# A change to a kernel

A Trainium2 kernel in Tile for eight cores. Each change is traced through the code before it is run; then its result is given, and at the end why.

## The inputs

From the reference program:

~~~python
kernel_name = 'mk_seq_postln_d1_jaxref_r4_91a93c'
~~~

The reference program's inputs, by name, type and shape, before any split over the cores:

~~~text
L0_attn_x: bfloat16 [16, 512, 256]
L0_attn_Wq: bfloat16 [256, 256]
L0_attn_Wk: bfloat16 [256, 256]
L0_attn_Wv: bfloat16 [256, 256]
L0_attn_gq: bfloat16 [16]
L0_attn_gk: bfloat16 [16]
L0_attn_Wo: bfloat16 [256, 256]
L0_attn_bo: bfloat16 [256]
L0_attn_ln_w: bfloat16 [256]
L0_attn_ln_b: bfloat16 [256]
L0_ffn_ln_gamma: bfloat16 [256]
L0_ffn_ln_beta: bfloat16 [256]
L0_ffn_mu: bfloat16 [256, 16, 16]
L0_ffn_scale: bfloat16 [1]
L0_ffn_w1: bfloat16 [16, 256, 64]
L0_ffn_b1: bfloat16 [16, 64]
L0_ffn_w2: bfloat16 [16, 64, 256]
L0_ffn_b2: bfloat16 [16, 256]
~~~

## The kernel

This version passes the check below. Parts that the changes do not touch are left out, as marked.

~~~python
import contextlib
import numpy as np
import ml_dtypes
from concourse import mybir, bass
from concourse.libnrt import get_dma_mask_from_physical, PhysicalAddress, logical_to_physical_core_id
A = mybir.ActivationFunctionType
O = mybir.AluOpType
X = mybir.AxisListType.X
BF = mybir.dt.bfloat16
F32 = mybir.dt.float32
THRESH = 0.29514
SHARP = 15.0
EPS = 1e-5
def input_shard_spec():
    return {"L0_attn_x": (("core_a", "core_b", "hbm"), None, None)}
T_HI = float(np.float32(THRESH).astype(ml_dtypes.bfloat16))
T_LO = THRESH - T_HI
def _consts():
    p = np.arange(128)
    a = np.zeros((128, 262), np.float32)
    a[:, 0:128] = np.eye(128)
    a[:, 128:256] = (p[:, None] // 16 == p[None, :] // 16)
# ... lines 23 to 36 left out
class Counted:
    def __init__(self, eng):
        self.eng, self.cols = eng, 0
    def matmul(self, out, lhsT, rhs, **kw):
        self.cols += int(np.prod(rhs.shape[1:]))
        return self.eng.matmul(out, lhsT=lhsT, rhs=rhs, **kw)
    def transpose(self, out, in_, ident):
        self.cols += 128
        return self.eng.transpose(out, in_, ident)
def kernel(tc, ins, outs):
    nc = tc.nc
    I = {k.replace("L0_", ""): v for k, v in ins.items()}
    out = outs[0]
    x = I["attn_x"]
    V, S, G = nc.vector, nc.scalar, nc.gpsimd
    T = Counted(nc.tensor)
    ET_ = mybir.EngineType
    with contextlib.ExitStack() as es:
        cp = es.enter_context(tc.tile_pool(name="const", bufs=1))
        wk = es.enter_context(tc.tile_pool(name="work", bufs=2))
        ps = es.enter_context(tc.tile_pool(name="psum", bufs=1, space=bass.MemoryType.PSUM))
        es.enter_context(tc.manual_schedule(engines={ET_.Activation, ET_.PE, ET_.DVE, ET_.Pool}))
        banks = {"sc": [ps.tile([128, 1024], F32, name=f"sc{i}") for i in range(2)],
                 "av": [ps.tile([128, 512], F32, name=f"av{i}") for i in range(2)],
                 "mi": [ps.tile([128, 512], F32, name=f"mi{i}") for i in range(2)]}
        turn = {k: 0 for k in banks}
        def psum(kind, shape, dt):
            t = banks[kind][turn[kind] % 2]
            turn[kind] += 1
            n = int(np.prod(shape[1:]))
            ap = t[:] if dt == F32 else t[:].bitcast(dt)
            ap = ap[0:shape[0], 0:n]
            if len(shape) == 3:
                ap = ap.rearrange("p (a b) -> p a b", a=shape[1])
            elif len(shape) == 4:
                ap = ap.rearrange("p (a b c) -> p a b c", a=shape[1], b=shape[2])
            return ap
        def misc(shape, dt=F32):
            return psum("mi", shape, dt)
        def avt(shape, dt=F32):
            return psum("av", shape, dt)
        def big(shape, dt=F32):
            return psum("sc", shape, dt)
        ca, cb = _consts()
        ctab = nc.inline_tensor(ca)
        ctab2 = nc.inline_tensor(cb)
        xt = [cp.tile([128, 4, 256], BF, name=f"x{b}") for b in range(2)]
        xTt = [cp.tile([128, 2, 512], BF, name=f"xT{b}") for b in range(2)]
        xr = [x[b].rearrange("(c p) d -> p c d", p=128) for b in range(2)]
        ct = cp.tile([128, 262], BF, name="ct")
        cu = cp.tile([128, 768], BF, name="cu")
        wqk = cp.tile([128, 2, 512], BF, name="wqk")
        wv = cp.tile([128, 2, 256], BF, name="wv")
        wo = cp.tile([128, 2, 256], BF, name="wo")
        cols = cp.tile([128, 4], BF, name="cols")
        g16 = cp.tile([16, 2], BF, name="g16")
        nc.sync.dma_start(out=xt[0][:, 0:2, :], in_=xr[0][:, 0:2, :])
        S.dma_start(out=ct[:], in_=ctab[:, :])
        nc.sync.dma_start(out=wqk[:, :, 0:256], in_=I["attn_Wq"].rearrange("(k p) n -> p k n", p=128))
        S.dma_start(out=wqk[:, :, 256:512], in_=I["attn_Wk"].rearrange("(k p) n -> p k n", p=128))
# ... lines 97 to 112 left out
        rows = cp.tile([128, 3, 256], BF, name="rows")
        for i, k in enumerate(("attn_bo", "ffn_ln_gamma", "ffn_ln_beta")):
            nc.sync.dma_start(out=rows[:, i, :], in_=I[k].rearrange("(o d) -> o d", o=1).to_broadcast([128, 256]))
        scl = cp.tile([128, 1], BF, name="scl")
        nc.sync.dma_start(out=scl[:], in_=I["ffn_scale"].rearrange("(o d) -> o d", o=1).to_broadcast([128, 1]))
        mu = cp.tile([128, 2, 256], BF, name="mu")
        nc.sync.dma_start(out=mu[:], in_=I["ffn_mu"].rearrange("(k p) e s -> p k (e s)", p=128))
        w1 = cp.tile([128, 2, 16, 64], BF, name="w1")
        for k in range(2):
            nc.sync.dma_start(out=w1[:, k], in_=I["ffn_w1"].rearrange("e (k p) h -> k p e h", p=128)[k])
        w2 = cp.tile([128, 8, 256], BF, name="w2")
        nc.sync.dma_start(out=w2[:], in_=I["ffn_w2"].rearrange("(q two) h d -> (two h) q d", two=2))
        b1 = cp.tile([8, 128], BF, name="b1")
        nc.sync.dma_start(out=b1[:], in_=I["ffn_b1"].rearrange("(q two) h -> q (two h)", two=2))
        b2 = cp.tile([16, 256], BF, name="b2")
        nc.sync.dma_start(out=b2[:], in_=I["ffn_b2"][:, :])
        ztab = nc.inline_tensor(np.zeros((128, 1024), ml_dtypes.bfloat16))
        every = [cp.tile([128, 7, 1024], BF, name=f"every{b}") for b in range(2)]
# ... lines 131 to 135 left out
        warm = cp.tile([128, 512], BF, name="warm")
        V.memset(warm[:].bitcast(U32), 0)
        ident = ct[:, 0:128]
# ... lines 139 to 141 left out
        epst = cp.tile([128, 1], F32, name="epst")
        V.memset(epst[:], EPS)
        ones = cp.tile([128, 128], BF, name="ones")
        V.memset(ones[:], 1.0)
        mk = cp.tile([128, 6], F32, name="mk")
        V.tensor_copy(mk[:], ct[:, 256:262])
        colf = cp.tile([128, 4], F32, name="colf")
        mhalf = cp.tile([128, 8], F32, name="mhalf")
        G.memset(mhalf[:], -0.5)
        onesf = cp.tile([128, 128], F32, name="onesf")
        G.memset(onesf[:], 1.0)
        vpad, hbd = [], []
        for b in range(2):
            vp = cp.tile([128, 4, 2, 256], BF, name=f"vpad{b}")
            G.memset(vp[:].bitcast(U32), 0)
            vpad.append(vp)
        for b in range(2):
            h_ = cp.tile([128, 8, 32], BF, name=f"hbd{b}")
            G.memset(h_[:].bitcast(U32), 0)
            hbd.append(h_)
        qT = [[cp.tile([128, 2, 512], BF, name=f"qT{b}{p}") for p in range(2)] for b in range(2)]
        kT = [[cp.tile([128, 2, 512], BF, name=f"kT{b}{p}") for p in range(2)] for b in range(2)]
        gs = [cp.tile([128, 2, 512], BF, name=f"gs{b}") for b in range(2)]
        xb = [cp.tile([128, 4, 256], F32, name=f"xb{b}") for b in range(2)]
        gqm = [cp.tile([128, 128], BF, name=f"gqm{p}") for p in range(2)]
        gkm = [cp.tile([128, 8], BF, name=f"gkm{p}") for p in range(2)]
        mus = cp.tile([128, 2, 256], BF, name="mus")
        wvp = cp.tile([128, 2, 256], BF, name="wvp")
# ... lines 170 to 173 left out
        sclf = cp.tile([128, 1], F32, name="sclf")
        st = [dict() for _ in range(2)]
        def newton(dst, src, n, pool=False):
            y = dst
            t = wk.tile([128, n], F32, name=f"nt{n}")
            V.tensor_scalar(y.bitcast(I32), src.bitcast(I32), 1, None, O.arith_shift_right)
            V.tensor_scalar(y.bitcast(I32), y.bitcast(I32), -1, 0x5F3759DF, O.mult, O.add)
            for _ in range(2):
                if pool:
                    G.tensor_tensor(t[:], y, y, O.mult)
                    G.tensor_tensor(t[:], t[:], src, O.mult)
                    G.tensor_scalar(t[:], t[:], -0.5, 1.5, O.mult, O.add)
                    G.tensor_tensor(y, t[:], y, O.mult)
                else:
                    V.tensor_tensor(t[:], y, y, O.mult)
                    V.scalar_tensor_tensor(t[:], t[:], -0.5, src, O.mult, O.mult)
                    V.scalar_tensor_tensor(y, t[:], 1.5, y, O.add, O.mult)
        def h16(ap):
            return ap.rearrange("p (h d) -> p h d", d=16)
        def prologue0():
            stats = cp.tile([128, 4, 6], F32, name="stats0")
            mv = cp.tile([128, 4, 2], F32, name="mv0")
            lv = cp.tile([128, 4], F32, name="lv0")
            rs = cp.tile([128, 4], F32, name="rs0")
            xh = wk.tile([128, 4, 256], BF, name="xh0", tag="t_xh", bufs=1)
            xnT = wk.tile([128, 2, 512], BF, name="xnT0", tag="t_xnT", bufs=1)
            sq = wk.tile([128, 4, 512], F32, name="sq0", tag="t_sq", bufs=1)
            ss = cp.tile([128, 128], F32, name="ss0")
            rn = cp.tile([128, 128], F32, name="rn0")
            qkh = wk.tile([128, 4, 512], BF, name="qkh0", tag="t_qkh", bufs=1)
            pqs = []
            def lnorm(h):
                for c in (2 * h, 2 * h + 1):
                    V.bn_stats(stats[:, c, :], xt[0][:, c, :])
                    V.bn_aggr(mv[:, c, :], stats[:, c, :])
                s2 = slice(2 * h, 2 * h + 2)
                S.activation(lv[:, s2], mv[:, s2, 1], A.Ln, bias=epst[:])
                S.activation(rs[:, s2], lv[:, s2], A.Exp, scale=-0.5)
                if h == 0:
                    V.tensor_copy(colf[:], cols[:])
            def project(h):
# ... lines 215 to 225 left out
                for ci in range(2):
                    c = 2 * h + ci
                    pq = (avt if h == 0 else misc)([128, 512])
                    for k in range(2):
                        T.matmul(pq[:], lhsT=xnT[:, k, c * 128:(c + 1) * 128], rhs=wqk[:, k, :], start=k == 0, stop=k == 1)
                    S.activation(sq[:, c, :], pq[:], A.Square)
                    pqs.append(pq)
            def norm():
                def red(c):
                    V.tensor_reduce(ss[:, c * 32:(c + 1) * 32], h16(sq[:, c, :]), X, O.add)
                def rsq(h):
                    sl = slice(64 * h, 64 * h + 64)
                    V.tensor_scalar_max(ss[:, sl], ss[:, sl], 1e-24)
                    S.activation(rn[:, sl], ss[:, sl], A.Ln)
                    S.activation(rn[:, sl], rn[:, sl], A.Exp, scale=-0.5)
                red(0)
                red(1)
                rsq(0)
                red(2)
                mul(0)
                red(3)
                rsq(1)
                S.preload_act_table(A.Sigmoid)
            def mul(h):
                for ci in range(2):
                    c = 2 * h + ci
                    V.tensor_tensor(h16(qkh[:, c, :]), h16(pqs[2 * h + ci][:]),
                                    rn[:, c * 32:(c + 1) * 32].unsqueeze(2).to_broadcast([128, 32, 16]), O.mult)
            def back(h):
                new = big if h == 0 else misc
                tg = []
                for g in range(2):
                    tq = new([128, 2, 256], BF)
                    tg.append(tq)
                    for w in range(2):
                        for ci in range(2):
                            T.transpose(tq[:, w, ci * 128:(ci + 1) * 128], qkh[:, 2 * h + ci, w * 256 + g * 128:w * 256 + (g + 1) * 128], ident)
                yield
                for g in range(2):
                    for p in range(2):
                        dk = kT[0][p][:, g, h * 256:(h + 1) * 256]
                        V.tensor_scalar(dk, tg[g][:, 1, :], mk[:, p:p + 1], mk[:, 4 + p:5 + p], O.mult, O.add)
                    for p in range(2):
                        dq = qT[0][p][:, g, h * 256:(h + 1) * 256]
                        if h == 0 and g == 0:
                            S.activation(dq, tg[g][:, 0, :], A.Identity, scale=mk[:, p:p + 1], bias=mk[:, 2 + p:3 + p])
                        else:
                            V.tensor_scalar(dq, tg[g][:, 0, :], mk[:, p:p + 1], mk[:, 2 + p:3 + p], O.mult, O.add)
                    yield
            return lnorm, project, norm, mul, back
        def gate_consts():
            pg = avt([128, 2])
            T.matmul(pg[:], lhsT=cu[0:16, 512:640], rhs=g16[:], start=True, stop=True)
            yield
            gc = cp.tile([128, 2], F32, name="gc")
            V.tensor_copy(gc[:], pg[:])
            for p in range(2):
                gm = cp.tile([128, 2], F32, name=f"gm{p}")
                V.tensor_scalar(gm[:], gc[:], mk[:, p:p + 1], None, O.mult)
                V.tensor_scalar(gqm[p][:], cu[:, 640:768], gm[:, 0:1], None, O.mult)
                V.tensor_scalar(gkm[p][:], cu[:, 640:768].rearrange("p (h d) -> p h d", d=16)[:, :, 0], gm[:, 1:2], None, O.mult)
        def values(b):
            for c2 in range(2):
                pg = misc([128, 2, 2, 8])
                for c in range(2):
                    cc = c2 * 2 + c
                    for g in range(2):
                        for p in range(2):
                            T.matmul(pg[:, c, g, :], lhsT=kT[b][p][:, g, cc * 128:(cc + 1) * 128], rhs=gkm[p][:], start=p == 0, stop=p == 1)
                pv = misc([128, 2, 256])
                for c in range(2):
                    cc = c2 * 2 + c
                    for k in range(2):
                        T.matmul(pv[:, c, :], lhsT=xTt[b][:, k, cc * 128:(cc + 1) * 128], rhs=wvp[:, k, :], start=k == 0, stop=k == 1)
                gk = wk.tile([128, 2, 16], F32, name="gk")
                V.tensor_copy(gk[:], pg.rearrange("p c g h -> p c (g h)"))
                for q in range(2):
                    dst = vpad[b][:, c2 * 2:c2 * 2 + 2, q, :].rearrange("p c (h q d) -> p c h q d", q=2, d=16)[:, :, :, q, :]
                    sv = pv.rearrange("p c (h q d) -> p c h q d", q=2, d=16)[:, :, :, q, :]
                    sg = gk[:].rearrange("p c (h q) -> p c h q", q=2)[:, :, :, q].unsqueeze(3).to_broadcast([128, 2, 8, 16])
                    V.tensor_tensor(dst, sv, sg, O.mult)
                yield
        def gates(b):
            for g in range(2):
                pg = misc([128, 512])
                for p in range(2):
                    T.matmul(pg[:], lhsT=gqm[p][:], rhs=qT[b][p][:, g, :], start=p == 0, stop=p == 1)
                V.tensor_copy(gs[b][:, g, :], pg[:])
                yield
        def resid(b):
            for c in range(4):
                G.tensor_tensor(xb[b][:, c, :], xt[b][:, c, :], rows[:, 0, :], O.add)
                yield
        def prologue1():
            b = 1
            stats = cp.tile([128, 4, 6], F32, name="stats1")
            mv = cp.tile([128, 4, 2], F32, name="mv1")
            ve = cp.tile([128, 4], F32, name="ve1")
            rs = cp.tile([128, 4], F32, name="rs1")
            xh = wk.tile([128, 4, 256], BF, name="xh1", tag="t_xh", bufs=1)
            xhT = cp.tile([128, 4, 2, 128], BF, name="xhT1")
            xnT = wk.tile([128, 2, 512], BF, name="xnT1", tag="t_xnT", bufs=1)
            for c in range(4):
                V.bn_stats(stats[:, c, :], xt[b][:, c, :])
                V.bn_aggr(mv[:, c, :], stats[:, c, :])
                if c == 1:
                    yield
            V.tensor_scalar(ve[:], mv[:, :, 1], EPS, None, O.add)
            G.tensor_tensor(rs[:], ve[:], mhalf[:, 0:4], O.pow)
            yield
            for c in range(4):
                (V if c < 2 else G).tensor_scalar(xh[:, c, :], xt[b][:, c, :], mv[:, c, 0:1], rs[:, c:c + 1], O.subtract, O.mult)
            nc.sync.dma_start_transpose(out=xhT[:].rearrange("p c k t -> p (c k) t"), in_=xh[:].rearrange("p c d -> p (c d)"))
            yield
            for k in range(2):
                V.tensor_scalar(xnT[:, k, :].rearrange("p (c t) -> p c t", c=4), xhT[:, :, k, :], colf[:, k:k + 1], colf[:, 2 + k:3 + k], O.mult, O.add)
            yield
            ss = cp.tile([128, 128], F32, name="ss1")
            rn = cp.tile([128, 128], F32, name="rn1")
            qr = wk.tile([128, 4, 512], F32, name="qr1", tag="t_sq", bufs=1)
            qkh = wk.tile([128, 4, 512], BF, name="qkh1", tag="t_qkh", bufs=1)
            qkT = cp.tile([128, 4, 4, 128], BF, name="qkT1")
            sqs = {}
            def red(c):
                V.tensor_reduce(ss[:, c * 32:(c + 1) * 32], h16(sqs[c][:]), X, O.add)
            def norm_h():
                V.tensor_scalar_max(ss[:], ss[:], 1e-24)
                newton(rn[:], ss[:], 128)
            def mul_h(h):
                for c in (2 * h, 2 * h + 1):
                    V.tensor_tensor(h16(qkh[:, c, :]), h16(qr[:, c, :]),
                                    rn[:, c * 32:(c + 1) * 32].unsqueeze(2).to_broadcast([128, 32, 16]), O.mult)
                cs = slice(2 * h, 2 * h + 2)
                nc.sync.dma_start_transpose(out=qkT[:, cs].rearrange("p c k t -> p (c k) t"), in_=qkh[:, cs, :].rearrange("p c d -> p (c d)"))
            def split_h(h):
                cs = slice(2 * h, 2 * h + 2)
                for p in range(2):
                    for (dst, off, cc) in ((kT, 2, 4), (qT, 0, 2)):
                        V.tensor_scalar(dst[b][p][:, :, 256 * h:256 * h + 256].rearrange("p g (c t) -> p c g t", c=2), qkT[:, cs, off:off + 2, :], mk[:, p:p + 1], mk[:, cc + p:cc + p + 1], O.mult, O.add)
            for c in range(4):
                pq = misc([128, 512])
                for k in range(2):
                    T.matmul(pq[:], lhsT=xnT[:, k, c * 128:(c + 1) * 128], rhs=wqk[:, k, :], start=k == 0, stop=k == 1)
                if c > 0:
                    red(c - 1)
                V.tensor_copy(qr[:, c, :], pq[:])
                sqs[c] = wk.tile([128, 512], BF, name="sq1")
                G.tensor_tensor(sqs[c][:], qr[:, c, :], qr[:, c, :], O.mult)
                yield
            red(3)
# ... lines 376 to 386 left out
        def scores(b, th, g, s, jp):
            t0 = th * 256
            sc = big([128, 2, 2, 256])
            for par in range(2):
                for jj in range(2):
                    j = jp * 2 + jj
                    T.matmul(sc[:, jj, par, :], lhsT=kT[b][par][32 * j:32 * j + 32, g, s * 128:(s + 1) * 128],
                             rhs=qT[b][par][32 * j:32 * j + 32, g, t0:t0 + 256], start=True, stop=True, tile_position=(32 * j, 0))
            rt = wk.tile([128, 2, 2, 256], BF, name="rt", tag="rt", bufs=14)
            S.activation(rt[:], sc[:], A.Sigmoid, scale=SHARP)
            return rt
        def gather(b, th, g, s, jp, rt):
            key = (b, th, g)
            if key not in avs:
                avs[key] = [avt([128, 512]), 0]
            av, n = avs[key]
            av = av[:, 0:256]
            for jj in range(2):
                for par in range(2):
                    c = 2 * jj + par
                    T.matmul(av[32 * c:32 * c + 32, :], lhsT=vpad[b][:, s, jp, g * 128 + 32 * c:g * 128 + 32 * c + 32],
                             rhs=rt[:, jj, par, :], start=n == 0, stop=n == 7, tile_position=(0, 32 * c))
            avs[key][1] = n + 1
            if n == 7:
                if g == 0:
                    st[b][f"coll{th}"] = cp.tile([128, 2, 256], BF, name=f"coll{b}{th}")
                V.tensor_tensor(st[b][f"coll{th}"][:, g, :], av[:], gs[b][:, g, th * 256:th * 256 + 256], O.mult)
        def post(b, th, tail=False):
            d = st[b]
            if th == 0:
                d["x1"] = cp.tile([128, 4, 256], F32, name=f"x1{b}")
                d["xn"] = cp.tile([128, 4, 256], BF, name=f"xn{b}")
                d["xuT"] = cp.tile([128, 2, 512], BF, name=f"xuT{b}")
            coll = d[f"coll{th}"]
            xu = wk.tile([128, 2, 256], BF, name="xu")
            py = misc([128, 2, 256])
            for cc in range(2):
                for g in range(2):
                    T.matmul(py[:, cc, :], lhsT=coll[:, g, cc * 128:(cc + 1) * 128], rhs=wo[:, g, :], start=g == 0, stop=g == 1)
            yield
            z = wk.tile([128, 2, 256], F32, name="z")
            stt = wk.tile([128, 2, 6], F32, name="stt")
            mv = wk.tile([128, 2, 2], F32, name="mvz")
            vv = wk.tile([128, 2, 2], F32, name="vv")
            rr = wk.tile([128, 2, 2], F32, name="rr")
            for cc in range(2):
                V.tensor_tensor(z[:, cc, :], py[:, cc, :], xb[b][:, th * 2 + cc, :], O.add)
                V.bn_stats(stt[:, cc, :], z[:, cc, :])
                V.bn_aggr(mv[:, cc, :], stt[:, cc, :])
            V.tensor_scalar(vv[:, :, 0], mv[:, :, 1], EPS, None, O.add)
            V.tensor_scalar(vv[:, :, 1], mv[:, :, 1], 1.0 + EPS, EPS * EPS, O.mult, O.add)
            G.tensor_tensor(rr[:], vv[:], mhalf[:, 0:4].rearrange("p (a b) -> p a b", a=2), O.pow)
            yield
            xg = wk.tile([128, 2, 256], F32, name="xg", bufs=1)
            sq = wk.tile([128, 2], F32, name="sqs")
            rn = wk.tile([128, 2], F32, name="rn2")
            for cc in range(2):
                V.scalar_tensor_tensor(xg[:, cc, :], z[:, cc, :], mv[:, cc, 0:1], rows[:, 1, :], O.subtract, O.mult)
            for cc in range(2):
                c = th * 2 + cc
                xn = d["xn"][:, c, :]
                V.scalar_tensor_tensor(xn, xg[:, cc, :], rr[:, cc, 1:2], rows[:, 2, :], O.mult, O.add)
                junk = wk.tile([128, 256], BF, name="junk")
                if tail:
                    S.activation(junk[:], xn, A.Square, accum_out=sq[:, cc:cc + 1])
                else:
                    V.scalar_tensor_tensor(junk[:], xn, 1.0, xn, O.mult, O.mult, accum_out=sq[:, cc:cc + 1])
            V.tensor_scalar_max(sq[:], sq[:], 1e-24)
            G.tensor_tensor(rn[:], sq[:], mhalf[:, 0:2], O.pow)
            yield
            for cc in range(2):
                c = th * 2 + cc
                V.tensor_scalar(xu[:, cc, :], d["xn"][:, c, :], rn[:, cc:cc + 1], None, O.mult)
                if not tail:
                    G.tensor_scalar(d["x1"][:, c, :], z[:, cc, :], mv[:, cc, 0:1], rr[:, cc, 0:1], O.subtract, O.mult)
            d["xu"] = xu
            if tail:
                nb = wk.tile([128, 2], F32, name="nb")
                V.scalar_tensor_tensor(nb[:], mv[:, :, 0], -1.0, rr[:, :, 0], O.mult, O.mult)
                yield
                for cc in range(2):
                    S.activation(d["x1"][:, th * 2 + cc, :], z[:, cc, :], A.Identity, scale=rr[:, cc, 0:1], bias=nb[:, cc:cc + 1])
            yield
        def post_t(b, th, dma=False):
            d = st[b]
            xu = d["xu"]
            if not dma:
                tp = misc([128, 2, 256], BF)
                for k in range(2):
                    for cc in range(2):
                        T.transpose(tp[:, k, cc * 128:(cc + 1) * 128], xu[:, cc, k * 128:(k + 1) * 128], ident)
                V.tensor_copy(d["xuT"][:, :, th * 256:th * 256 + 256], tp[:])
            else:
                for cc in range(2):
                    c = th * 2 + cc
                    nc.sync.dma_start_transpose(out=d["xuT"][:, :, c * 128:(c + 1) * 128], in_=xu[:, cc, :])
        def prep_mu():
            V.tensor_copy(sclf[:], scl[:])
            m2 = wk.tile([128, 2, 256], BF, name="m2")
            G.tensor_tensor(m2[:], mu[:], mu[:], O.mult)
            yield
            pn = misc([128, 2])
            for sh in range(2):
                for k in range(2):
                    T.matmul(pn[:, sh:sh + 1], lhsT=m2[:, k, sh * 128:(sh + 1) * 128], rhs=ones[:, 0:1], start=k == 0, stop=k == 1)
            nm = wk.tile([128, 2], F32, name="nm")
            V.tensor_scalar_max(nm[:], pn[:], 1e-24)
            rm = wk.tile([128, 2], F32, name="rm")
            G.tensor_tensor(rm[:], nm[:], mhalf[:, 0:2], O.pow)
            yield
            V.tensor_scalar(rm[:], rm[:], sclf[:], None, O.mult)
            dg = wk.tile([128, 2, 128], F32, name="dgm")
            for sh in range(2):
                V.tensor_scalar(dg[:, sh, :], ident, rm[:, sh:sh + 1], None, O.mult)
            yield
            pr = misc([128, 256])
            for sh in range(2):
                T.matmul(pr[:, sh * 128:(sh + 1) * 128], lhsT=onesf[:], rhs=dg[:, sh, :], start=True, stop=True)
            for k in range(2):
                V.tensor_tensor(mus[:, k, :], mu[:, k, :], pr[:], O.mult)
            yield
        def logT(dst, b, sh, stop=True):
            for k in range(2):
                T.matmul(dst, lhsT=mus[:, k, sh * 128:(sh + 1) * 128], rhs=st[b]["xuT"][:, k, :], start=k == 0, stop=stop and k == 1)
        def ffn_a(b, tail=False):
            d = st[b]
            xuT = d["xuT"]
            nr = wk.tile([128, 4], F32, name="nr")
            d["dr"] = dr = wk.tile([128, 4, 128], BF, name="dr")
            d["ncx"] = ncx = wk.tile([128, 2], F32, name="ncx")
            if tail:
                d["LT"] = LT = big([128, 2, 512])
                for sh in range(2):
                    logT(LT[:, sh, :], b, sh)
                V.tensor_reduce(ncx[:], LT[:], X, O.max, negate=True)
            else:
                for sh in range(2):
                    LT = misc([128, 512])
                    logT(LT[:], b, sh)
                    V.tensor_reduce(ncx[:, sh:sh + 1], LT[:], X, O.max, negate=True)
                    yield
            for c2 in range(2):
                L = misc([128, 2, 256])
                for c in range(2):
                    for k in range(2):
                        T.matmul(L[:, c, :], lhsT=xuT[:, k, (c2 * 2 + c) * 128:(c2 * 2 + c + 1) * 128], rhs=mus[:, k, :], start=k == 0, stop=k == 1)
                V.tensor_reduce(nr[:, c2 * 2:c2 * 2 + 2], L[:], X, O.max, negate=True)
                for c in range(2):
                    V.tensor_scalar(dr[:, c2 * 2 + c, :], ident, nr[:, c2 * 2 + c:c2 * 2 + c + 1], None, O.mult)
                yield
        def exp_mm(b, tail=False):
            d = st[b]
            if tail:
                LT = [d["LT"][:, 0, :], d["LT"][:, 1, :]]
            else:
                LT = []
# ... lines 543 to 551 left out
        def exps(b):
            d = st[b]
            LT, L2 = d["LTs"], d["L2"]
            d["ET"] = wk.tile([128, 2, 512], BF, name="ET", bufs=1)
            d["CT"] = wk.tile([128, 2, 512], BF, name="CT", bufs=1)
            d["den"] = wk.tile([128, 2], F32, name="den")
            S.preload_act_table(A.Exp)
            for sh in range(2):
                S.activation(d["ET"][:, sh, :], LT[sh], A.Exp, bias=d["ncx"][:, sh:sh + 1], accum_out=d["den"][:, sh:sh + 1])
            S.activation(d["CT"][:], L2[:], A.Exp)
            S.preload_act_table(A.Sigmoid)
        def ffn_b(b, tail=False):
            d = st[b]
            ET, CT, den, xn = d["ET"], d["CT"], d["den"], d["xn"]
            rd = wk.tile([128, 2], F32, name="rd")
            E = wk.tile([128, 2, 4, 128], BF, name="E", bufs=1)
            V.reciprocal(rd[:], den[:])
            for sh in range(2):
                V.tensor_scalar(ET[:, sh, :], ET[:, sh, :], rd[:, sh:sh + 1], None, O.mult)
                if tail:
                    te = misc([128, 4, 128], BF)
                    for c in range(4):
                        T.transpose(te[:, c, :], ET[:, sh, c * 128:(c + 1) * 128], ident)
                    if sh == 0:
                        V.tensor_copy(E[:, sh], te[:])
                    else:
                        S.copy(E[:, sh], te[:])
            if not tail:
                nc.sync.dma_start_transpose(out=E[:].rearrange("p a c t -> p (a c) t"), in_=ET[:].rearrange("p a n -> p (a n)"))
            yield
            sT = wk.tile([128, 2, 256], BF, name="sT")
            for k in range(2):
                pst = misc([128, 256])
                for c in range(4):
                    T.matmul(pst[:].rearrange("p (a s) -> p a s", a=2), lhsT=xn[:, c, k * 128:(k + 1) * 128], rhs=E[:, :, c, :], start=c == 0, stop=c == 3)
                if tail and k == 1:
                    S.copy(sT[:, k, :], pst[:])
                else:
                    V.tensor_copy(sT[:, k, :], pst[:])
            yield
            hp = misc([128, 8, 32])
            T.matmul(hp[:].rearrange("p a b -> p (a b)"), lhsT=b1[:], rhs=sel8, start=True, stop=False, skip_group_check=True)
            for q in range(8):
                for k in range(2):
                    T.matmul(hp[:, q, :], lhsT=w1[:, k, 2 * q:2 * q + 2, :].rearrange("p a b -> p (a b)"), rhs=sT[:, k, 32 * q:32 * q + 32], start=False, stop=k == 1, skip_group_check=True)
            d["hp"] = hp
            cs = misc([128, 4])
            for c in range(4):
                for sh in range(2):
                    T.matmul(cs[:, c:c + 1], lhsT=CT[:, sh, c * 128:(c + 1) * 128], rhs=ones[:, 0:1], start=sh == 0, stop=sh == 1)
            d["rc"] = wk.tile([128, 4], F32, name="rc")
            V.reciprocal(d["rc"][:], cs[:])
            yield
        def erf(b):
            d = st[b]
            d["er"] = wk.tile([128, 8, 32], F32, name="er")
            S.activation(d["er"][:], d["hp"][:], A.Erf, scale=float(1.0 / np.sqrt(2.0)))
        def ffn_c(b, tail=False):
            d = st[b]
            er, hp, CT, rc, x1 = d["er"], d["hp"], d["CT"], d["rc"], d["x1"]
            for i in range(2):
                V.scalar_tensor_tensor(hbd[b][64 * i:64 * i + 64, :, 16 * i:16 * i + 16], er[64 * i:64 * i + 64, :, 16 * i:16 * i + 16], 1.0,
                                       hp[64 * i:64 * i + 64, :, 16 * i:16 * i + 16], O.add, O.mult)
            yield
            so = misc([128, 2, 256])
            for sh in range(2):
                T.matmul(so[:, sh, :], lhsT=sel16[:, sh * 128:(sh + 1) * 128], rhs=b2[:], start=sh == 0, stop=False, skip_group_check=True)
            for q in range(8):
                r = 32 * (q % 4)
                T.matmul(so[r:r + 32, q // 4, :], lhsT=hbd[b][:, q, :], rhs=w2[:, q, :], start=False, stop=True, skip_group_check=True, tile_position=(0, r))
            sos = wk.tile([128, 2, 256], BF, name="sos")
            V.tensor_scalar(sos[:], so[:], 0.5, None, O.mult)
            yield
            d["fin"] = fin = cp.tile([128, 4, 256], BF, name=f"fin{b}")
            for h in range(2):
                po = misc([128, 2, 256])
                for ci in range(2):
                    c = 2 * h + ci
                    for sh in range(2):
                        T.matmul(po[:, ci, :], lhsT=CT[:, sh, c * 128:(c + 1) * 128], rhs=sos[:, sh, :], start=sh == 0, stop=sh == 1)
                z = wk.tile([128, 2, 256], F32, name="z2")
                stt = wk.tile([128, 2, 6], F32, name="stt2")
                mv = wk.tile([128, 2, 2], F32, name="mvz2")
                vv = wk.tile([128, 2], F32, name="vv2")
                rr = wk.tile([128, 2], F32, name="rr2")
                for ci in range(2):
                    c = 2 * h + ci
                    V.scalar_tensor_tensor(z[:, ci, :], po[:, ci, :], rc[:, c:c + 1], x1[:, c, :], O.mult, O.add)
                    V.bn_stats(stt[:, ci, :], z[:, ci, :])
                    V.bn_aggr(mv[:, ci, :], stt[:, ci, :])
                V.tensor_scalar(vv[:], mv[:, :, 1], EPS, None, O.add)
                G.tensor_tensor(rr[:], vv[:], mhalf[:, 0:2], O.pow)
                yield
                for ci in range(2):
                    V.tensor_scalar(fin[:, 2 * h + ci, :], z[:, ci, :], mv[:, ci, 0:1], rr[:, ci:ci + 1], O.subtract, O.mult)
        def send(cc_, b, slot, c0, c1):
            fin = st[b]["fin"]
            for arm in tc.SwitchCoreId([ET_.Pool], n=128):
                r = arm.logical % 8
                if r == 0:
                    if slot == 0:
                        cc_.wait_entry_barrier(synchronizes=[every[b][:]])
                    cc_.wait_inc(cc_.sems[slot], 80, acquire=[every[b][:, :, c0 * 256:c1 * 256]])
                    continue
                dst = PhysicalAddress.from_phys(logical_to_physical_core_id(arm.logical - r))
                m = get_dma_mask_from_physical(int(arm) % 128, dst.phys)
                cc_.remote_dma(every[b][:, r - 1, c0 * 256:c1 * 256], fin[:, c0:c1, :].rearrange("p c d -> p (c d)"),
                               remote_sem=cc_.sems[slot], pid=dst.pnc, routing_id=dst.rid, dma_engine_mask=m)
        def store(b, c0, c1):
            fin = st[b]["fin"]
            nc.sync.dma_start(out=out[b].rearrange("(c p) d -> p c d", p=128)[:, c0:c1, :], in_=fin[:, c0:c1, :])
            for r in range(1, 8):
                nc.sync.dma_start(out=out[2 * r + b].rearrange("(c p) d -> p c d", p=128)[:, c0:c1, :],
                                  in_=every[b][:, r - 1, c0 * 256:c1 * 256].rearrange("p (c d) -> p c d", d=256))
        def run(gen):
            for _ in gen:
                pass
        def nx(gen):
            next(gen, None)
        wp = big([128, 2, 512])
        def heat(n):
            for i in range(n):
                T.matmul(wp[:, i % 2, :], lhsT=warm[:, 0:128], rhs=warm[:], start=True, stop=True)
        heat(11)
        lnorm, project, norm, mul, back = prologue0()
# ... lines 677 to 682 left out
        for b in range(2):
            order += [(b, 0, g, s, jp) for g in range(2) for s in range(2) for jp in range(2)]
            order += [(b, 0, g, s, jp) for g in range(2) for s in range(2, 4) for jp in range(2)]
            order += [(b, 1, g, s, jp) for g in range(2) for s in range(4) for jp in range(2)]
        rts, done = {}, [0]
        def sc_(i):
            if i < 64:
                rts[i] = scores(*order[i])
        def av_(hi):
            while done[0] < min(hi, 64):
                gather(*order[done[0]], rts.pop(done[0]))
                done[0] += 1
        def spin(n, dst):
            for _ in range(n):
                nc.tensor.matmul(dst, lhsT=warm[:, 0:128], rhs=warm[:, 0:256], start=False, stop=True, skip_group_check=True)
        def idle_av():
            if done[0] < 64:
                key = order[done[0]][:3]
                bank = avs[key][0] if key in avs else banks["av"][turn["av"] % 2][:]
            else:
                bank = banks["av"][turn["av"] % 2][:]
            return bank[:, 256:512]
        heat(6)
        norm()
        b0 = back(0)
        nx(b0)
        gcs = gate_consts()
        nx(gcs)
        nx(b0)
        spin(5, banks["av"][1][:, 256:512])
        sc_(0)
        nx(b0)
        plan = {}
        def at(slot, fn, *args):
            plan.setdefault(slot, []).append((fn, args))
        def seq(gen, *slots):
            for i in slots:
                at(i, nx, gen)
        at(0, mul, 1)
        p1 = prologue1()
        seq(p1, 1, 2, 5, 10, 11, 13, 15, 17, 19, 20, 21, 24, 25)
        seq(back(1), 3, 3, 4)
        seq(gcs, 4)
        v0, v1 = values(0), values(1)
        seq(v0, 6, 8)
        seq(resid(0), 6, 7, 8, 9)
        seq(gates(0), 9, 10)
        seq(resid(1), 22, 23, 24, 25)
        pm = prep_mu()
        seq(pm, 12, 14, 16, 18)
        po = {(b, th): post(b, th, (b, th) == (1, 1)) for b in range(2) for th in range(2)}
        seq(po[0, 0], 22, 23, 26, 28)
        at(28, post_t, 0, 0, True)
        seq(v1, 30, 32)
        seq(gates(1), 33, 34)
        seq(po[0, 1], 36, 37, 39, 41)
        at(42, post_t, 0, 1)
        fa = [ffn_a(0), ffn_a(1, True)]
        fb = [ffn_b(0), ffn_b(1, True)]
        fc = [ffn_c(0), ffn_c(1, True)]
        seq(fa[0], 44, 45, 46, 47)
        at(49, exp_mm, 0)
        at(49, exps, 0)
        seq(fb[0], 50, 53, 55)
        at(56, erf, 0)
        seq(po[1, 0], 51, 52, 54, 57)
        at(58, post_t, 1, 0, True)
        seq(fc[0], 57, 58, 60, 62, 63)
        cum = 0
        for i in range(64):
            sc_(i + 1)
            T.cols, n0 = 0, done[0]
            for fn, args in plan.get(i, []):
                fn(*args)
            bg = T.cols
            if i >= 8 and i % 2 == 0:
                av_(min(i, 4 * (i - 7)))
            cum += 256 + bg + 256 * (done[0] - n0) - 860
            if cum < 0:
                n = -(-(-cum) // 256)
                spin(n, idle_av())
                cum += 256 * n
            cum = min(cum, 256)
        with tc.collective(replica_groups=[list(range(8))], shared_outs=[every[0][:]], sems=1) as cc_:
            send(cc_, 0, 0, 0, 4)
        store(0, 0, 4)
        av_(64)
        nx(po[1, 1])
        nx(po[1, 1])
        nx(po[1, 1])
        nx(po[1, 1])
        post_t(1, 1)
        run(po[1, 1])
        run(fa[1])
        exp_mm(1, True)
        exps(1)
        run(fb[1])
        erf(1)
        run(fc[1])
        with tc.collective(replica_groups=[list(range(8))], shared_outs=[every[1][:]], sems=2, stream="late") as cc_:
            send(cc_, 1, 0, 0, 2)
# ... lines 784 to 787 left out
~~~

## The check

Each version is built for the chip and then run in the instruction-level simulator with its race detector on. The run must end, and the outputs must be finite and agree with the reference within bounds. A version can fail by a data race, a semaphore race, a deadlock, NaN or inf, wrong values, a read of memory that it has not written, or a refusal by the build. The simulator fills memory that was never written with NaN and refuses most reads of bytes that still belong to an earlier tile. Tile gives a tile its slot at its first write; tiles of one tag take their slots in the order in which the code first writes them, while other ready work may be reordered; a deadlock over slots is found when the kernel is built.

## Change 1, to the kernel above

~~~diff
--- before.py
+++ after.py
@@ -60,8 +60,17 @@
                  "av": [ps.tile([128, 512], F32, name=f"av{i}") for i in range(2)],
                  "mi": [ps.tile([128, 512], F32, name=f"mi{i}") for i in range(2)]}
         turn = {k: 0 for k in banks}
+        held = {}
+        def hold(ap):
+            held["last"] = held["mi"]
+            return ap
+        def release():
+            held["last"] = None
         def psum(kind, shape, dt):
+            if kind == "mi" and held.get("last") == turn[kind] % 2:
+                turn[kind] += 1
             t = banks[kind][turn[kind] % 2]
+            held[kind] = turn[kind] % 2
             turn[kind] += 1
             n = int(np.prod(shape[1:]))
             ap = t[:] if dt == F32 else t[:].bitcast(dt)
@@ -162,7 +171,6 @@
         qT = [[cp.tile([128, 2, 512], BF, name=f"qT{b}{p}") for p in range(2)] for b in range(2)]
         kT = [[cp.tile([128, 2, 512], BF, name=f"kT{b}{p}") for p in range(2)] for b in range(2)]
         gs = [cp.tile([128, 2, 512], BF, name=f"gs{b}") for b in range(2)]
-        xb = [cp.tile([128, 4, 256], F32, name=f"xb{b}") for b in range(2)]
         gqm = [cp.tile([128, 128], BF, name=f"gqm{p}") for p in range(2)]
         gkm = [cp.tile([128, 8], BF, name=f"gkm{p}") for p in range(2)]
         mus = cp.tile([128, 2, 256], BF, name="mus")
@@ -244,8 +252,10 @@
                 red(2)
                 mul(0)
                 red(3)
+                yield
                 rsq(1)
                 S.preload_act_table(A.Sigmoid)
+                yield
             def mul(h):
                 for ci in range(2):
                     c = 2 * h + ci
@@ -312,10 +322,6 @@
                     T.matmul(pg[:], lhsT=gqm[p][:], rhs=qT[b][p][:, g, :], start=p == 0, stop=p == 1)
                 V.tensor_copy(gs[b][:, g, :], pg[:])
                 yield
-        def resid(b):
-            for c in range(4):
-                G.tensor_tensor(xb[b][:, c, :], xt[b][:, c, :], rows[:, 0, :], O.add)
-                yield
         def prologue1():
             b = 1
             stats = cp.tile([128, 4, 6], F32, name="stats1")
@@ -334,11 +340,11 @@
             G.tensor_tensor(rs[:], ve[:], mhalf[:, 0:4], O.pow)
             yield
             for c in range(4):
-                (V if c < 2 else G).tensor_scalar(xh[:, c, :], xt[b][:, c, :], mv[:, c, 0:1], rs[:, c:c + 1], O.subtract, O.mult)
+                V.tensor_scalar(xh[:, c, :], xt[b][:, c, :], mv[:, c, 0:1], rs[:, c:c + 1], O.subtract, O.mult)
             nc.sync.dma_start_transpose(out=xhT[:].rearrange("p c k t -> p (c k) t"), in_=xh[:].rearrange("p c d -> p (c d)"))
             yield
             for k in range(2):
-                V.tensor_scalar(xnT[:, k, :].rearrange("p (c t) -> p c t", c=4), xhT[:, :, k, :], colf[:, k:k + 1], colf[:, 2 + k:3 + k], O.mult, O.add)
+                (V if k == 0 else G).tensor_scalar(xnT[:, k, :].rearrange("p (c t) -> p c t", c=4), xhT[:, :, k, :], colf[:, k:k + 1], colf[:, 2 + k:3 + k], O.mult, O.add)
             yield
             ss = cp.tile([128, 128], F32, name="ss1")
             rn = cp.tile([128, 128], F32, name="rn1")
@@ -353,7 +359,7 @@
                 newton(rn[:], ss[:], 128)
             def mul_h(h):
                 for c in (2 * h, 2 * h + 1):
-                    V.tensor_tensor(h16(qkh[:, c, :]), h16(qr[:, c, :]),
+                    (V if c % 2 == 0 else G).tensor_tensor(h16(qkh[:, c, :]), h16(qr[:, c, :]),
                                     rn[:, c * 32:(c + 1) * 32].unsqueeze(2).to_broadcast([128, 32, 16]), O.mult)
                 cs = slice(2 * h, 2 * h + 2)
                 nc.sync.dma_start_transpose(out=qkT[:, cs].rearrange("p c k t -> p (c k) t"), in_=qkh[:, cs, :].rearrange("p c d -> p (c d)"))
@@ -361,7 +367,7 @@
                 cs = slice(2 * h, 2 * h + 2)
                 for p in range(2):
                     for (dst, off, cc) in ((kT, 2, 4), (qT, 0, 2)):
-                        V.tensor_scalar(dst[b][p][:, :, 256 * h:256 * h + 256].rearrange("p g (c t) -> p c g t", c=2), qkT[:, cs, off:off + 2, :], mk[:, p:p + 1], mk[:, cc + p:cc + p + 1], O.mult, O.add)
+                        (V if p == 0 else G).tensor_scalar(dst[b][p][:, :, 256 * h:256 * h + 256].rearrange("p g (c t) -> p c g t", c=2), qkT[:, cs, off:off + 2, :], mk[:, p:p + 1], mk[:, cc + p:cc + p + 1], O.mult, O.add)
             for c in range(4):
                 pq = misc([128, 512])
                 for k in range(2):
@@ -417,55 +423,72 @@
                 d["x1"] = cp.tile([128, 4, 256], F32, name=f"x1{b}")
                 d["xn"] = cp.tile([128, 4, 256], BF, name=f"xn{b}")
                 d["xuT"] = cp.tile([128, 2, 512], BF, name=f"xuT{b}")
+            xu = wk.tile([128, 2, 256], BF, name="xu")
+            assert held.get('last') is None
+            py = hold(misc([128, 2, 256]))
+            for cc in range(2):
+                T.matmul(py[:, cc, :], lhsT=ident, rhs=xt[b][:, th * 2 + cc, :], start=cc == 0, stop=False, skip_group_check=True)
+                T.matmul(py[:, cc, :], lhsT=ones[0:1, :], rhs=rows[0:1, 0, :], start=False, stop=False, skip_group_check=True)
+            if tail:
+                yield
             coll = d[f"coll{th}"]
-            xu = wk.tile([128, 2, 256], BF, name="xu")
-            py = misc([128, 2, 256])
-            for cc in range(2):
-                for g in range(2):
-                    T.matmul(py[:, cc, :], lhsT=coll[:, g, cc * 128:(cc + 1) * 128], rhs=wo[:, g, :], start=g == 0, stop=g == 1)
-            yield
-            z = wk.tile([128, 2, 256], F32, name="z")
+            for g in range(2):
+                for cc in range(2):
+                    T.matmul(py[:, cc, :], lhsT=coll[:, g, cc * 128:(cc + 1) * 128], rhs=wo[:, g, :], start=False, stop=g == 1, skip_group_check=True)
+            yield
             stt = wk.tile([128, 2, 6], F32, name="stt")
             mv = wk.tile([128, 2, 2], F32, name="mvz")
             vv = wk.tile([128, 2, 2], F32, name="vv")
             rr = wk.tile([128, 2, 2], F32, name="rr")
+            sn = wk.tile([128, 2], F32, name="sn")
             for cc in range(2):
-                V.tensor_tensor(z[:, cc, :], py[:, cc, :], xb[b][:, th * 2 + cc, :], O.add)
-                V.bn_stats(stt[:, cc, :], z[:, cc, :])
+                V.bn_stats(stt[:, cc, :], py[:, cc, :])
+            for cc in range(2):
                 V.bn_aggr(mv[:, cc, :], stt[:, cc, :])
             V.tensor_scalar(vv[:, :, 0], mv[:, :, 1], EPS, None, O.add)
             V.tensor_scalar(vv[:, :, 1], mv[:, :, 1], 1.0 + EPS, EPS * EPS, O.mult, O.add)
             G.tensor_tensor(rr[:], vv[:], mhalf[:, 0:4].rearrange("p (a b) -> p a b", a=2), O.pow)
+            if not tail:
+                G.tensor_tensor(sn[:], vv[:, :, 0], rr[:, :, 0], O.mult)
+                G.tensor_tensor(sn[:], sn[:], rr[:, :, 1], O.mult)
             yield
             xg = wk.tile([128, 2, 256], F32, name="xg", bufs=1)
             sq = wk.tile([128, 2], F32, name="sqs")
             rn = wk.tile([128, 2], F32, name="rn2")
             for cc in range(2):
-                V.scalar_tensor_tensor(xg[:, cc, :], z[:, cc, :], mv[:, cc, 0:1], rows[:, 1, :], O.subtract, O.mult)
+                if tail:
+                    V.scalar_tensor_tensor(xg[:, cc, :], py[:, cc, :], mv[:, cc, 0:1], rows[:, 1, :], O.subtract, O.mult)
+                else:
+                    x1 = d["x1"][:, th * 2 + cc, :]
+                    V.tensor_scalar(x1, py[:, cc, :], mv[:, cc, 0:1], rr[:, cc, 0:1], O.subtract, O.mult)
+                    G.tensor_tensor(xg[:, cc, :], x1, rows[:, 1, :], O.mult)
+            if not tail:
+                release()
+                yield
             for cc in range(2):
-                c = th * 2 + cc
-                xn = d["xn"][:, c, :]
-                V.scalar_tensor_tensor(xn, xg[:, cc, :], rr[:, cc, 1:2], rows[:, 2, :], O.mult, O.add)
-                junk = wk.tile([128, 256], BF, name="junk")
+                xn = d["xn"][:, th * 2 + cc, :]
+                V.scalar_tensor_tensor(xn, xg[:, cc, :], rr[:, cc, 1:2] if tail else sn[:, cc:cc + 1], rows[:, 2, :], O.mult, O.add)
                 if tail:
+                    junk = wk.tile([128, 256], BF, name="junk")
                     S.activation(junk[:], xn, A.Square, accum_out=sq[:, cc:cc + 1])
-                else:
+            if not tail:
+                for cc in range(2):
+                    xn = d["xn"][:, th * 2 + cc, :]
+                    junk = wk.tile([128, 256], BF, name="junk")
                     V.scalar_tensor_tensor(junk[:], xn, 1.0, xn, O.mult, O.mult, accum_out=sq[:, cc:cc + 1])
             V.tensor_scalar_max(sq[:], sq[:], 1e-24)
             G.tensor_tensor(rn[:], sq[:], mhalf[:, 0:2], O.pow)
             yield
             for cc in range(2):
-                c = th * 2 + cc
-                V.tensor_scalar(xu[:, cc, :], d["xn"][:, c, :], rn[:, cc:cc + 1], None, O.mult)
-                if not tail:
-                    G.tensor_scalar(d["x1"][:, c, :], z[:, cc, :], mv[:, cc, 0:1], rr[:, cc, 0:1], O.subtract, O.mult)
+                V.tensor_scalar(xu[:, cc, :], d["xn"][:, th * 2 + cc, :], rn[:, cc:cc + 1], None, O.mult)
             d["xu"] = xu
             if tail:
                 nb = wk.tile([128, 2], F32, name="nb")
                 V.scalar_tensor_tensor(nb[:], mv[:, :, 0], -1.0, rr[:, :, 0], O.mult, O.mult)
                 yield
                 for cc in range(2):
-                    S.activation(d["x1"][:, th * 2 + cc, :], z[:, cc, :], A.Identity, scale=rr[:, cc, 0:1], bias=nb[:, cc:cc + 1])
+                    S.activation(d["x1"][:, th * 2 + cc, :], py[:, cc, :], A.Identity, scale=rr[:, cc, 0:1], bias=nb[:, cc:cc + 1])
+                release()
             yield
         def post_t(b, th, dma=False):
             d = st[b]
@@ -580,16 +603,17 @@
                 nc.sync.dma_start_transpose(out=E[:].rearrange("p a c t -> p (a c) t"), in_=ET[:].rearrange("p a n -> p (a n)"))
             yield
             sT = wk.tile([128, 2, 256], BF, name="sT")
+            pst = misc([128, 2, 256])
             for k in range(2):
-                pst = misc([128, 256])
                 for c in range(4):
-                    T.matmul(pst[:].rearrange("p (a s) -> p a s", a=2), lhsT=xn[:, c, k * 128:(k + 1) * 128], rhs=E[:, :, c, :], start=c == 0, stop=c == 3)
+                    T.matmul(pst[:, k, :].rearrange("p (a s) -> p a s", a=2), lhsT=xn[:, c, k * 128:(k + 1) * 128], rhs=E[:, :, c, :], start=c == 0, stop=c == 3)
                 if tail and k == 1:
-                    S.copy(sT[:, k, :], pst[:])
+                    S.copy(sT[:, k, :], pst[:, k, :])
                 else:
-                    V.tensor_copy(sT[:, k, :], pst[:])
-            yield
-            hp = misc([128, 8, 32])
+                    V.tensor_copy(sT[:, k, :], pst[:, k, :])
+            yield
+            assert held.get('last') is None
+            hp = hold(misc([128, 8, 32]))
             T.matmul(hp[:].rearrange("p a b -> p (a b)"), lhsT=b1[:], rhs=sel8, start=True, stop=False, skip_group_check=True)
             for q in range(8):
                 for k in range(2):
@@ -612,6 +636,7 @@
             for i in range(2):
                 V.scalar_tensor_tensor(hbd[b][64 * i:64 * i + 64, :, 16 * i:16 * i + 16], er[64 * i:64 * i + 64, :, 16 * i:16 * i + 16], 1.0,
                                        hp[64 * i:64 * i + 64, :, 16 * i:16 * i + 16], O.add, O.mult)
+            release()
             yield
             so = misc([128, 2, 256])
             for sh in range(2):
@@ -702,16 +727,19 @@
             else:
                 bank = banks["av"][turn["av"] % 2][:]
             return bank[:, 256:512]
-        heat(6)
-        norm()
+        heat(5)
+        nrm = norm()
+        nx(nrm)
         b0 = back(0)
         nx(b0)
         gcs = gate_consts()
         nx(gcs)
         nx(b0)
-        spin(5, banks["av"][1][:, 256:512])
+        nx(nrm)
+        spin(7, banks["av"][1][:, 256:512])
         sc_(0)
         nx(b0)
+        spin(7, banks["av"][1][:, 256:512])
         plan = {}
         def at(slot, fn, *args):
             plan.setdefault(slot, []).append((fn, args))
@@ -720,34 +748,34 @@
                 at(i, nx, gen)
         at(0, mul, 1)
         p1 = prologue1()
-        seq(p1, 1, 2, 5, 10, 11, 13, 15, 17, 19, 20, 21, 24, 25)
-        seq(back(1), 3, 3, 4)
-        seq(gcs, 4)
+        seq(p1, 1, 2)
+        seq(gcs, 3)
+        seq(p1, 4, 8, 9, 10, 11, 12, 14, 15, 16, 20, 21)
+        seq(back(1), 3, 4, 5)
         v0, v1 = values(0), values(1)
-        seq(v0, 6, 8)
-        seq(resid(0), 6, 7, 8, 9)
-        seq(gates(0), 9, 10)
-        seq(resid(1), 22, 23, 24, 25)
+        seq(v0, 6, 7)
+        seq(gates(0), 13, 14)
         pm = prep_mu()
-        seq(pm, 12, 14, 16, 18)
+        seq(pm, 15, 17, 18, 19)
         po = {(b, th): post(b, th, (b, th) == (1, 1)) for b in range(2) for th in range(2)}
-        seq(po[0, 0], 22, 23, 26, 28)
-        at(28, post_t, 0, 0, True)
-        seq(v1, 30, 32)
-        seq(gates(1), 33, 34)
-        seq(po[0, 1], 36, 37, 39, 41)
+        seq(po[0, 0], 20, 21, 23, 24, 26)
+        at(26, post_t, 0, 0, True)
+        seq(v1, 24, 25)
+        seq(gates(1), 27, 28)
+        seq(po[0, 1], 35, 36, 37, 39, 41)
         at(42, post_t, 0, 1)
         fa = [ffn_a(0), ffn_a(1, True)]
         fb = [ffn_b(0), ffn_b(1, True)]
         fc = [ffn_c(0), ffn_c(1, True)]
-        seq(fa[0], 44, 45, 46, 47)
-        at(49, exp_mm, 0)
-        at(49, exps, 0)
-        seq(fb[0], 50, 53, 55)
-        at(56, erf, 0)
-        seq(po[1, 0], 51, 52, 54, 57)
-        at(58, post_t, 1, 0, True)
-        seq(fc[0], 57, 58, 60, 62, 63)
+        seq(fa[0], 43, 44, 45, 46)
+        at(48, exp_mm, 0)
+        at(48, exps, 0)
+        seq(fb[0], 49, 52)
+        seq(po[1, 0], 51, 52, 53, 54, 56)
+        seq(fb[0], 54)
+        at(55, erf, 0)
+        at(56, post_t, 1, 0, True)
+        seq(fc[0], 56, 57, 59, 61, 62)
         cum = 0
         for i in range(64):
             sc_(i + 1)
@@ -757,7 +785,7 @@
             bg = T.cols
             if i >= 8 and i % 2 == 0:
                 av_(min(i, 4 * (i - 7)))
-            cum += 256 + bg + 256 * (done[0] - n0) - 860
+            cum += 256 + bg + 256 * (done[0] - n0) - 880
             if cum < 0:
                 n = -(-(-cum) // 256)
                 spin(n, idle_av())
@@ -766,11 +794,10 @@
         with tc.collective(replica_groups=[list(range(8))], shared_outs=[every[0][:]], sems=1) as cc_:
             send(cc_, 0, 0, 0, 4)
         store(0, 0, 4)
+        nx(po[1, 1])
         av_(64)
-        nx(po[1, 1])
-        nx(po[1, 1])
-        nx(po[1, 1])
-        nx(po[1, 1])
+        for _ in range(4):
+            nx(po[1, 1])
         post_t(1, 1)
         run(po[1, 1])
         run(fa[1])
~~~

### Trace

1. Hunks in order.
- `psum`: adds `held`, `hold`, `release`; while a hold stands, kind "mi" skips the held bank.
- Tile `xb` and generator `resid` go.
- `norm` becomes a generator of two yields.
- `prologue1`: some work on `xh`, `xnT`, `qkh` and the split changes between V and G.
- `post`: residual and bias enter PSUM by matmul; `z` goes; `py` is held; `sn` is new; there is one more step.
- `ffn_b`: `pst` is one [128,2,256] bank use; `hp` is held; `ffn_c` releases it.
- Startup: different heat and spin counts, `nrm` advanced twice.
- Plan: nearly all slots move, including `gates(0)` from 9, 10 to 13, 14.
- Loop constant 860 becomes 880; one `nx(po[1, 1])` goes before `av_(64)`.

2. Bank rotation. `held.get("last")` is None at first, and `None == 0` is false, so nothing skips. With bank 0 held, `turn` even is bumped to odd, giving bank 1; `turn` odd gives bank 1 directly. The held bank is never handed out. During a hold every "mi" request gets the same other bank, so can code needing two live "mi" banks run inside a hold? `values` does: `pg` is read by `V.tensor_copy(gk[:], ...)` after `pv` is written. Hold spans follow from the plan.
- `po[0,0]` holds at 20 and releases in its third step at 23. `v0` is at 6, 7 and `v1` at 24, 25, outside it.
- `po[0,1]` holds 35 to 37; nothing needing two "mi" banks is planned there.
- `po[1,0]` holds 51 to 53; `fb[0]` step two is at 52. The old `pst` used two allocations; now it is one, and each half has its own columns.
- `hp` is held at 54. In slot 54 `po[1,0]` was registered first and had already released at 53, so the assert holds. `fc[0]` releases at 56.
- `po[1,1]` starts after the loop with nothing held, and releases in `run(po[1, 1])`, before `fb[1]` asserts.
The hold scheme closes.

3. Accumulation in `py`. The first matmul has `start=cc == 0`, true for cc 0: the Trainium skill (PSUM) says this clears bits over the whole 2 KiB bank and the quadrants written. For cc 1, columns 256 to 511 have clear bits, so its `start=False` overwrites. Later matmuls add, and none has a start. The sum is x plus bias plus projection, equal to the old `z`. The operand `ones[0:1, :]` is [1,128] against `rows[0:1, 0, :]` [1,256]; contraction is 1 and the output is [128,256]. Legal.

4. `pst`: k=0 ends its group before k=1 starts with a bit clear. The clear leaves data intact. The copy of half 0 and the matmul into half 1 touch one bank on different engines; Tile orders same-bank pairs within a tensor. Closed.

5. `sn`. `rr0 = vv0^-0.5`, so `vv0*rr0*rr1 = rr1/rr0`. `xg = (z-m)*rr0*gamma`, times `sn` gives `(z-m)*rr1*gamma`. This matches the former expression. The operands of the new G work here are `vv`, `rr`, `sn`, `x1`, `rows`, `xg`: all SBUF, so the ban on GpSimd touching PSUM is kept. The moved G work in `prologue1` reads `xhT`, `colf`, `qr`, `rn`, `qkT`, `mk`: also SBUF. Parts of `prologue1` are left out and are not guessed at.

6. `norm`: the first `nx` reaches `mul(0)` and `red(3)`; `back(0)` needs only `mul(0)`. The second `nx(nrm)` runs `rsq(1)` before slot 0's `mul(1)`. `sc_(0)` follows the second `nx(b0)`, which writes g=0 of kT and qT. Closed.

7. `back(1)` at 3, 4, 5: kT h=1 is complete at 5. `sc_(8)`, the first with s=2, is issued in slot 7. `values(0)` at 6 and 7 writes `vpad[0]`; the first gather is in slot 8. Closed.

8. `gates(0)` is a producer moved later: `seq(gates(0), 13, 14)`. Who reads `gs[0]`, and when? `gather` has, at n == 7, `V.tensor_tensor(st[b][f"coll{th}"][:, g, :], av[:], gs[b][:, g, th * 256:...], O.mult)`. Order for b=0, th=0:
- indices 0 to 3: g=0, s 0 and 1; n = 0 to 3 for key (0,0,0);
- indices 4 to 7: g=1;
- indices 8 to 11: g=0, s 2 and 3; n = 4 to 7;
- indices 12 to 15: g=1.
So index 11 reads `gs[0][:, 0, 0:256]`. The start of `order` is in left-out lines, but the printed loop appends 32 entries per b and all users bound the list at 64, so it begins empty.

9. When is index 11 gathered? The call is `if i >= 8 and i % 2 == 0: av_(min(i, 4 * (i - 7)))`.
- i=8: min(8,4)=4, indices 0 to 3.
- i=10: min(10,12)=10, indices 4 to 9.
- i=12: min(12,20)=12, indices 10 and 11.
Thus the multiply is issued in slot 12. The only writer of `gs[0][:, 0, :]` is `V.tensor_copy(gs[b][:, g, :], pg[:])` in `gates(0)`, first step in slot 13. No memset covers `gs`. Before the change it was slot 9, ahead of the read.

10. Could the order be repaired by scheduling? Both reader and writer are on V, traced read first, and DVE is in `manual_schedule`'s engines. A dependency from tracing would be write-after-read, keeping the write later. The read therefore meets a tile with no earlier write. The g=1 read is index 15, in slot 16, after slot 14; it is fine.

11. Remaining places. `coll0` for `po[0,0]` at 20: 18 gathers done by slot 18. `po[0,1]` at 35 needs 32, done at 32. `po[1,0]` at 51 needs 48, done at 48. `gates(1)` at 27, 28 precedes index 43. `prep_mu` at 15 to 19 precedes `ffn_a` at 43. `po[1,1]` gets one plus four steps, reaching `d["xu"]` before `post_t(1, 1)`. The tail's first step does not read `coll1`, as its fetch follows the added yield. All close.

12. Weighing: one certain fault, on every schedule: `gs[0][:, 0, 0:256]` is read in slot 12, before its first write in slot 13. A never-written tile holds NaN in the simulator, and the read itself is the first thing met. The build might object to a read with no earlier write, a lesser possibility. The forecast is a read of unwritten memory.

Verdict before the run: it reads memory that it has not written, or goes out of bounds (chance of passing: 3 in 100).

### Result

The version read memory that it had not written, or went out of bounds.

~~~text
concourse.bass_interp.WorkerFailure: Worker process crashed during simulation: 1 (exit code 1), 2 (exit code 1), 3 (exit code 1), 4 (exit code 1), 5 (exit code 1), 6 (exit code 1), 7 (exit code 1), 8 (exit code 1)
Worker 1 raised RuntimeError: Attempt to read data for sbuf tensor gs0_210 (id: 45) accessed memory that's uninitialized
(The other workers' errors are in this exception's `raised`, and on stderr.)
~~~

## Trying a fix

Steps 8 to 10 found this fault: `gs0_210` in the message is `gs[0]`, which index 11 multiplies in slot 12 while `gates(0)` first writes it in slot 13. A repair must place both `gates` steps after slot 5 and before slot 12.

~~~diff
--- before.py
+++ after.py
@@ -755,5 +755,5 @@
         v0, v1 = values(0), values(1)
         seq(v0, 6, 7)
-        seq(gates(0), 13, 14)
+        seq(gates(0), 9, 10)
         pm = prep_mu()
         seq(pm, 15, 17, 18, 19)
~~~

Slots 9 and 10 follow `gcs` at 3 and `back(1)` at 5, so `gqm` and `qT[0]` are written, and they precede the multiply in slot 12. They share slots with `prologue1`, but each step finishes with its own bank before the next request, and no hold stands then. The bank count by slot 15 is unchanged; only spin counts shift. A second fault hidden by the first, perhaps touching left-out lines, is the remaining risk, and looks small. Chance of passing: 88 in 100.

The patched version passed the check.

The patched version passed, so the fault is cured with no added wait, though it was not run on a chip. It takes back one rescheduling, `gates(0)` at 13, 14. "must place both `gates` steps after slot 5 and before slot 12" is too strict: planned functions precede `av_`, so slot 12 serves g=0. The g=1 step may wait until slot 16, and slot 5 works too, since `back(1)` is registered first. "only spin counts shift" is not exact either: the two `gates(0)` requests now fall between those of `prologue1`, so the second `pq` of `prologue1` and the g=0 `pg` each get the other "mi" bank.

## Why change 1 failed

A tile needs its first write traced ahead of its first read, and in this hand-written plan the slot numbers, and within one slot the order of issue, give that order. Within a slot the planned functions run before `av_`. The original kernel was protected by `seq(gates(0), 9, 10)`. A chip would be harmed too (not run): the multiply would use whatever bytes lay in that part of `gs[0]`, and the result enters `coll0` and the output.

The trace in hindsight. The forecast was right. Steps 8 and 9 decided it, and both hold: after i=8, 10 and 12 the gathers done are 4, 10 and 12. Step 8 rested partly on the left-out start of `order`, inferred empty from the bounds of 64; the message fits that. Step 10 leaned on likely builder behaviour under `manual_schedule`; the run shows that the read did come first and that the build raised no objection. The patched version changes only the `gates(0)` slots. It therefore leaves the held banks, the `py` accumulation and the moved G work as steps 2, 3 and 5 judged them, and its pass agrees with them.

To carry over. When a hand-written slot plan is shifted, recompute for each moved producer the slot of its first consumer, including consumers issued by a separate rule such as `av_`, and check that the producer's slot is no later and, if equal, traced first.
